# A change to a kernel

A Trainium2 kernel in raw Bass for eight cores. Each change is traced through the code before it is run; then its result is given, and at the end why.

## The inputs

From the reference program:

~~~python
kernel_name = 'mk_macaron_d1_jaxref_1024_1448ea'
def setup_inputs(seed: int = 0):
    np.random.seed(seed)
    _w = jnp.asarray
    def _L0_attn_setup():
        import jax, jax.numpy as jnp
        import numpy as np
        DIM = 1024
        DIM_HEAD = 128
        HEADS = 8
        DIM_INNER = DIM_HEAD * HEADS
        key = jax.random.key(seed)
        k_x, k_qkv, k_out = jax.random.split(key, 3)
        x = jax.random.normal(k_x, (2, 2048, DIM), dtype=jnp.float32)
        gamma = jnp.ones((DIM,), dtype=jnp.float32)
        w_qkv = jax.random.uniform(k_qkv, (DIM_INNER * 3, DIM), dtype=jnp.float32, minval=-1.0, maxval=1.0) / np.sqrt(DIM)
        w_out = jax.random.uniform(k_out, (DIM, DIM_INNER), dtype=jnp.float32, minval=-1.0, maxval=1.0) / np.sqrt(DIM_INNER)
        return {'x': x, 'gamma': gamma, 'w_qkv': w_qkv, 'w_out': w_out}
    _L0_attn_in = _L0_attn_setup()
    def _L0_ffn_setup():
        import jax, jax.numpy as jnp
        import numpy as np
        LORA_DIM = 16
        LORA_TOKEN_INDEX = 1
        B, S, D, H = (4, 2048, 1024, 4096)
        key = jax.random.key(seed)
        ks = jax.random.split(key, 6)
        x = jax.random.normal(ks[0], (B, S, D), dtype=jnp.float32)
        W1 = jax.random.normal(ks[1], (H, D), dtype=jnp.float32) * 0.02
        b1 = jnp.zeros((H,), dtype=jnp.float32)
        W2 = jax.random.normal(ks[2], (D, H), dtype=jnp.float32) * 0.02
        b2 = jnp.zeros((D,), dtype=jnp.float32)
        scale = jnp.asarray(0.001, dtype=jnp.float32)
        return {'x': x, 'W1': W1, 'b1': b1, 'W2': W2, 'b2': b2, 'scale': scale}
    _L0_ffn_in = _L0_ffn_setup()
    _d = {
        "L0_attn_x": _L0_attn_in["x"],
        "L0_attn_gamma": _L0_attn_in["gamma"],
        "L0_attn_w_qkv": _L0_attn_in["w_qkv"],
        "L0_attn_w_out": _L0_attn_in["w_out"],
        "L0_ffn_W1": _L0_ffn_in["W1"],
        "L0_ffn_b1": _L0_ffn_in["b1"],
        "L0_ffn_W2": _L0_ffn_in["W2"],
        "L0_ffn_b2": _L0_ffn_in["b2"],
        "L0_ffn_scale": _L0_ffn_in["scale"],
    }
    _x0 = _d["L0_attn_x"]
    _d["L0_attn_x"] = jax.random.normal(jax.random.fold_in(jax.random.key(seed), 1), (16, 2048, 1024), dtype=_x0.dtype)
    del _x0
    return _d
~~~

## The kernel

This version passes the check below. Parts that the changes do not touch are left out, as marked.

~~~python
import contextlib
import numpy as np
import ml_dtypes
import concourse.bass as bass
import concourse.mybir as mybir
F32 = mybir.dt.float32
BF16 = mybir.dt.bfloat16
AF = mybir.ActivationFunctionType
ALU = mybir.AluOpType
AX = mybir.AxisListType
bfnp = ml_dtypes.bfloat16
DM = 1024
S = 2048
BPC = 2
H = 4096
CC = 8
HC = 32
DH = 128
HEADS = 8
# ... lines 20 to 48 left out
        self.sem, self.step, self.known = sem, step, known
# ... lines 50 to 54 left out
    def at(self, key):
        return self.known[key] if self.known is not None else 1
COMPUTE_SIGS = (
    "sum_mm", "sq_mm", "tr_mm", "even_mm", "h_mm", "m_mm", "proj_mm", "nrm_mm", "s_mm", "rs_mm", "pv_mm", "op_mm",
    "sq", "musq", "lnv", "rstd", "lt_ev", "odd", "gelu", "ev", "proj_ev", "nsq", "bnd_mm", "nmask", "nln", "nsqrt", "exp", "b2h",
    "add", "var", "sub", "xnd", "nmax", "nprod", "nneg", "recip", "hi", "lo", "comb", "take", "oaev", "resa", "wbt", "zero",
    "tsum", "ssum", "rad", "rap", "addp", "xnp",
)
DMA_SIGS = ("ini", "late", "xs0", "xs1", "xs2", "fl0", "fl1", "wc0", "wc1", "wc2", "last") + tuple(
    f"xl{i}" for i in range(8)) + tuple(f"st{i}" for i in range(8)) + tuple(
    f"sp{i}" for i in range(4)) + tuple(f"rl{i}" for i in range(3))
def fresh(st, seq, ti):
    return ti == 0 and not (st == "f1" and seq > 0)
def quads(st, seq, ti, p):
    if ti == 1 and p == 0:
        return [(n, nh) for nh in range(2) for n in range(3)] + [(3, 0), (3, 1)]
    if fresh(st, seq, ti) and p == 0:
        first = [(0, 0), (1, 0), (0, 1), (1, 1)]
    else:
        first = [(0, 0), (0, 1), (1, 0), (1, 1)]
    return first + [(n, nh) for n in range(2, 4) for nh in range(2)]
def next_norms(st, seq, ti):
    if ti == 0:
        return (st, seq, NT), (st, seq, NT + 512)
    if st == "f1":
        return ("at", seq, 0), ("at", seq, 512)
    if seq + 1 < BPC:
        return ("f1", seq + 1, 0), ("f1", seq + 1, 512)
    return None
AT_SLABS = [(hh, n) for hh in range(NHALF) for n in (2, 0, 1)] + [(0, 3), (1, 3)]
FEED = [(seq, st, idx) for seq in range(BPC) for st in ("f1", "f2") for idx in range(16)]
RAW_POS = (0, 1, 2, 0, 1, 0, 2, 1)
SUM_POS = {4: 2, 5: 1, 6: 0, 7: 2}
SUMS = ("S2", "S1", "S3", "S4")
PRODUCTS = ((0, "raw", 0, 0), (1, "raw", 1, 1), (0, "sum", 0, 4), (2, "sum", 1, 3),
            (0, "sum", 2, 5), (2, "sum", 3, 2), (0, "raw", 3, 6))
OUT_OF = ((0, 0), (0, 0), (0, 1), (1, 1), (1, 1), (0, 1), (1, 0))
FINAL_POS = {(0, 0): 1, (0, 1): 5, (1, 0): 6, (1, 1): 4}
NE = 6
def slot_of(st, seq, pos):
    return (pos - seq - (st == "f2")) % 3
def dram_slab(idx):
    p, n = divmod(idx, 8)
    return 2 * n + p if n < 4 else 8 + 4 * p + n - 4
def ev_no(f, ti, p, j, pos):
    return EV_NO[f, ti, p, j, pos]
EVICTED = ((0, 2, 3, 4), (0, 2, 3, 4, 6))
ON_DVE = ((1, 5, 6), (1, 5))
BIASED = (0, 2, 4, 6)
EV_KEYS = [((st, seq), ti, p, j, pos) for seq in range(BPC) for st in ("f1", "f2") for ti in range(2)
           for p in range(2) for j in range(4) for pos in EVICTED[p]]
EV_NO = {key: n for n, key in enumerate(EV_KEYS)}
AHEAD = 3
UNITS = [(h, qb) for h in range(HEADS) for qb in range(4)]
FIRST = [("v", 0, t) for t in range(8)]
FIRST += [(kind, h, nb) for kind in "qk" for h in range(2) for nb in range(2)]
FIRST += [("q", 0, 2), ("k", 0, 2), ("q", 1, 2), ("k", 1, 2)] + [("v", 0, t) for t in range(8, 12)]
FIRST += [("q", 0, 3), ("k", 0, 3)] + [("v", 0, t) for t in range(12, 16)] + [("q", 1, 3), ("k", 1, 3)]
LATER = []
for _h in range(2, HEADS):
    LATER += [(kind, _h, nb) for kind in "qk" for nb in range(4)]
# ... lines 116 to 121 stand in the diff
    def settle(self):
        later = []
        for t, item in sorted(self.due, key=lambda d: d[0]):
            if t <= self.now and not (self.open and item[0] in ("norm", "bound")):
                self.items.append(item)
            else:
                later.append((t, item))
        self.due = later
    def hurry(self, ui):
        self.items += [item for t, item in self.due if item[0] in ("comb", "tail") and item[3] == ui]
        self.due = [d for d in self.due if not (d[1][0] in ("comb", "tail") and d[1][3] == ui)]
    def add(self, item, time):
        self.items.append(item)
        self.now += time
        self.settle()
    def after(self, time, item):
        self.due.append((self.now + time, item))
    def half(self, kind, h, nb, half):
        self.open = half == 0
# ... lines 141 to 156 stand in the diff
        for half in range(2):
            o.half(*group, half)
    later = [group + (half,) for group in LATER for half in range(2)]
    ops = [("op", 0, oc, half) for oc in range(OPS) for half in range(2)]
    scored, g = [], 0
    for ui, (h, qb) in enumerate(UNITS):
        nkt = qb * 4 + 4
        todo = [(ui, kt) for kt in range(len([1 for u, _, _ in scored if u == ui]), nkt)]
        if ui + 1 < len(UNITS):
            todo += [(ui + 1, kt) for kt in range(AHEAD)]
        put = 0
        for kt in range(nkt):
            while todo and len(scored) <= AHEAD:
                u, k = todo.pop(0)
                o.add(("s",) + UNITS[u] + (k, g, u), 0.2)
                scored.append((u, k, g))
                g += 1
            u, k, gi = scored.pop(0)
            assert (u, k) == (ui, kt)
            o.add(("pv", h, qb, kt, gi, ui), 0.25)
            if kt == 1:
                o.hurry(ui - 1)
            if kt % 8 == 7 or kt == nkt - 1:
                o.add(("sum", h, qb, kt // 8, gi, ui), 0.25 * (kt % 8 + 1) / 4)
            while put < (HALVES[h][qb] * (kt + 1) + nkt - 1) // nkt:
                o.half(*(ops if h == HEADS - 1 else later).pop(0))
                put += 1
        if qb > 0:
            o.items.append(("split", h, qb, ui))
            o.after(2.0, ("comb", h, qb, ui))
            o.after(2.0, ("tail", h, qb, ui))
        else:
            o.items.append(("tail", h, qb, ui))
# ... lines 190 to 195 stand in the diff
AT_MEAN = {5: 1024, 9: 1536}
AT_MUSQ = {5: 1024, 9: 1536}
AT_RSTD = {6: 1024, 13: 1536}
SCHED = attn_order()
S_BANK = (0, 1, 2)
SUM_OF = {i[4]: (i[5], i[3] // 8) for i in SCHED if i[0] == "pv"}
RING = 12
LAST_G = {i[5]: i[4] for i in SCHED if i[0] == "pv"}
LAST_PROJ = [i[1:4] for i in SCHED if i[0] == "proj"][-1]
def emit(tables):
    nc = bass.Bass("TRN2", target_bir_lowering=False, dynamic_dma_scratch_size=8192)
    C = host_constants()
    xT = nc.dram_tensor("xT", [BPC, CC, 128, S], F32, kind="ExternalInput").ap()
    outT = nc.dram_tensor("outT", [BPC, CC, 128, S], F32, kind="ExternalOutput").ap()
    wall = nc.dram_tensor("wall", [NSLAB, 128, SLABW], F32, kind="ExternalInput").ap()
    smallh = nc.dram_tensor("smallh", [128, SM_W], F32, kind="ExternalInput").ap()
    kept = nc.dram_tensor("kept", [2 * BPC, 16, 128, SLABW], BF16).ap()
    consts = {k: nc.inline_tensor(v, name=k).ap() for k, v in C.items()}
    with contextlib.ExitStack() as ctx:
        def sb(name, shape, dtype):
            return ctx.enter_context(nc.sbuf_tensor(name, shape, dtype))
        R = sb("R", [128, CC * S], F32)
        arena = sb("arena", [128, HC * NT], BF16)
        xn = sb("xn", [128, CC * S], BF16)
        wb = [sb(f"wb{i}", [128, SLABW], BF16) for i in range(3)]
        tA = sb("tA", [128, 512], F32)
        tB = sb("tB", [128, 512], F32)
        rstd = sb("rstd", [128, 512], F32)
        tC = sb("tC", [128, 512], F32)
        sqt = sb("sqt", [128, 1024], BF16)
        pb = sb("pb", [128, 512 * RING], BF16)
        lt = sb("lt", [128, DM], BF16)
        oddc = [sb(f"oddc{i}", [128, 64], F32) for i in range(2)]
        small = sb("small", [128, SM_W], F32)
        b2half = sb("b2half", [128, CC], F32)
        ident = sb("ident", [128, 128], BF16)
        meanb = sb("meanb", [128, 128], BF16)
        onesb = sb("onesb", [128, 128], BF16)
        meanf = sb("meanf", [128, 128], F32)
        partb = sb("partb", [128, 128], BF16)
        tri = sb("tri", [128, 128], BF16)
        cols = sb("cols", [128, 6], F32)
        nrm = sb("nrm", [128, 2], F32)
        nrd = sb("nrd", [128, 8], F32)
        nrx = sb("nrx", [128, 4], F32)
        negm = sb("negm", [128, HEADS], F32)
        b1c = small[:, SM_B1:SM_B1 + HC]
        gamc = small[:, SM_GAM:SM_GAM + CC]
        scol = small[:, SM_SCALE:SM_SCALE + 1]
        F = [xn[:, 8192 + 4096 * i: 12288 + 4096 * i].bitcast(F32) for i in range(2)]
        nsq = [t[:, 256 * i: 256 * (i + 1)].bitcast(BF16) for t in (tC, rstd) for i in range(2)]
        hi, lo = sqt[:, 0:512], sqt[:, 512:1024]
# ... lines 248 to 258 left out
        def xsl(st, cc, n0, w=512):
# ... lines 260 to 273 left out
        def r_ready(e, st, seq, n0, cc):
            if st == "f1" and seq == 0:
                name = ("xs0", "xs1", "xs2", "xs2")[n0 // 512]
                e.wait_ge(g[name].sem, g[name].at(7 if name == "xs2" else 3))
            elif st == "f1":
                for c in range(CC):
                    e.wait_ge(g[f"xl{c}"].sem, g[f"xl{c}"].at((seq, n0 // NT)))
            elif st == "at":
                added(e, seq, "f1", cc, n0)
# ... lines 283 to 289 left out
        def qcol(h, nb):
            return (QO0 + h * S if h < 5 else V0 + (h - 5) * S) + nb * 512
# ... lines 292 to 295 left out
        def ln_places(st, n0):
            if (st, n0) == ("at", 1536):
                return tB, tA, rstd, 6, 4
            if (st, n0) in (("f1", 0), ("f1", NT), ("at", 0), ("f2", 512), ("f2", NT)):
# ... lines 300 to 307 left out
        def summed_on_dve(st, seq, n0):
            return (st, seq) == ("f1", 0) and n0 < NT or st == "at" and n0 >= NT
        def odd_at(st, seq):
            return oddc[(2 * seq + (st == "f2")) % 2]
        def released(st, seq, ti, p, n):
            f = (st, seq)
            before = (f, ti, p - 1) if p else (f, ti - 1, 1) if ti else (("f2", seq - 1), 1, 1) if st == "f1" else None
# ... lines 315 to 334 left out
        def stored(e, feed, n_over):
            seq, st, idx = feed
            e.wait_ge(g[f"sp{n_over % 4}"].sem, g[f"sp{n_over % 4}"].at((seq, st, n_over)))
        def attn_slab(e, seq, hh, n):
            m = AT_SLABS.index((hh, n))
# ... lines 340 to 342 left out
        def tensor_program(pe):
# ... lines 344 to 348 left out
            def ln_mean(st, seq, n0):
                k = (st, seq, n0)
                src, _, _, b, _ = ln_places(st, n0)
# ... lines 352 to 357 left out
            def ln_square(st, seq, n0, cc):
# ... lines 359 to 362 left out
                pe.wait_ge(g["sq"].sem, g["sq"].at((k, cc)))
# ... lines 364 to 374 left out
            def even_row(feed, half):
                seq, st, idx = feed
                p, n = divmod(idx, 8)
# ... lines 378 to 385 left out
                freed[4] = ("wbt", (feed, half if n >= 4 else 1))
            def weights(st, seq, ti, p, n, half):
                if ti == 0:
                    pe.wait_ge(g["wbt"].sem, g["wbt"].at(((seq, st, 8 * p + n), half)))
# ... lines 390 to 392 left out
            def side(st, seq, ti, p, slot):
# ... lines 394 to 413 left out
                if a[0] == "f1" and a[2] == 0:
                    if slot == 46:
                        turn_tokens("f1", a[1])
                    if slot == 49:
                        even_row((a[1], "f1", 0), 0)
# ... lines 419 to 463 left out
            def start():
                for cc in range(CC):
                    ln_square("f1", 0, 0, cc)
                ln_mean("f1", 0, 0)
                for cc in range(CC):
                    ln_square("f1", 0, 512, cc)
                turn_tokens("f1", 0)
                even_row((0, "f1", 0), 0)
                ln_mean("f1", 0, 512)
            def attn(seq):
                wo = {}
                def out_projection(qb, oc, b, f0, f1):
# ... lines 476 to 479 left out
                    for f8 in range(f0, f1):
# ... lines 481 to 484 left out
                    if f1 == 2 * HPH:
                        m.then_inc(g["op_mm"].sem, g["op_mm"].up((seq, qb, oc)))
                        freed[b] = ("resa", (seq, oc, qb * 512))
                pe.wait_ge(g["late"].sem, g["late"].at("all"))
                turn, scoring, groups = 0, False, 0
                for item in SCHED:
                    what = item[0]
                    if what in ("proj", "op", "norm", "bound"):
                        rot = (6, 7) if scoring else (0, 1, 2)
                        b = rot[turn % len(rot)]
                    if what == "proj":
                        _, kind, h, nb, half = item
                        if half == 0:
# ... lines 498 to 505 left out
                            wt = attn_slab(pe, seq, h // (1 if kind == "v" else 4), "qkv".index(kind))
                            pe.wait_ge(g["xnd"].sem,
                                       g["xnd"].at(("at", seq, (nb // 4 if kind == "v" else nb) * 512, CC - 1)))
                        for cc in range(4 * half, 4 * half + 4):
                            if kind == "v":
                                m = pe.matmul(ps[b][:, :], xsl("at", cc, nb * 128, 128),
                                              wt[:, cc * 512:(cc + 1) * 512], start=(cc == 0), stop=(cc == CC - 1))
                            else:
                                c0 = cc * 512 + (h % 4) * 128
                                m = pe.matmul(ps[b][:, :], wt[:, c0:c0 + 128], xsl("at", cc, nb * 512),
                                              start=(cc == 0), stop=(cc == CC - 1))
                        if half == 1:
                            m.then_inc(g["proj_mm"].sem, g["proj_mm"].up((seq, kind, h, nb)))
                            freed[b] = ("proj_ev", (seq, kind, h, nb))
                            turn += 1
                    elif what == "op":
                        _, _, qb, oc, half = item
# ... lines 523 to 526 left out
                    elif what == "norm":
                        _, kind, h = item
# ... lines 529 to 535 left out
                    elif what == "bound":
                        h = item[1]
# ... lines 538 to 543 left out
                    elif what == "s":
                        _, h, qb, kt, gi, ui = item
# ... lines 546 to 563 left out
                    elif what == "pv":
                        _, h, qb, kt, gi, ui = item
# ... lines 566 to 575 left out
                    elif what == "sum":
                        _, h, qb, batch, gi, ui = item
# ... lines 578 to 592 left out
                    elif what == "comb":
                        _, h, qb, ui = item
# ... lines 595 to 621 left out
            for seq in range(BPC):
                if seq == 0:
                    start()
                ffn("f1", seq)
                attn(seq)
                ffn("f2", seq)
        def scalar_program(act):
            held = {}
            def free(name):
                for s, k in held.get(name, ()):
                    act.wait_ge(g[s].sem, g[s].at(k))
            def ln_square(st, seq, n0, cc):
# ... lines 634 to 637 left out
                act.activation(sqt[:, pr * 512:(pr + 1) * 512], rsl(cc, n0), AF.Square).then_inc(
                    g["sq"].sem, g["sq"].up((k, cc)))
                held[f"sqt{pr}"] = [("sq_mm", (k, cc))]
            def ln_musq(st, seq, n0):
                k = (st, seq, n0)
                _, mus, _, b, _ = ln_places(st, n0)
# ... lines 644 to 647 left out
            def ln_rstd(st, seq, n0):
                k = (st, seq, n0)
                _, mus, dev, _, _ = ln_places(st, n0)
# ... lines 651 to 658 left out
                if (st, n0) != ("at", NT):
                    held["tA"] = last
                    held["rstd"] = last
# ... lines 662 to 664 left out
            def tokens(st, seq):
# ... lines 666 to 674 left out
                held["lt"] = [("even_mm", (last, 1))]
                held[f"odd{(2 * seq + (st == 'f2')) % 2}"] = [("wbt", (last, 1))]
# ... lines 677 to 684 left out
            def ffn(st, seq):
                f = (st, seq)
                for ti in range(2):
                    for p in range(2):
# ... lines 689 to 701 left out
                        for j in range(4):
                            for pos, (bank, _, _, _) in enumerate(PRODUCTS):
# ... lines 704 to 719 left out
            def side(st, seq, ti, p, slot):
# ... lines 721 to 736 left out
                if a[0] == "f1" and a[2] == 0 and slot == 47:
                    tokens("f1", a[1])
            def attn(seq):
                turn, scoring, groups = 0, False, 0
                for item in SCHED:
                    what = item[0]
                    if what == "s" and not scoring:
                        scoring, turn = True, 0
                        for name, pos in (("rad", 5), ("rap", 6)):
                            act.wait_ge(g[name].sem, g[name].at((("f1", seq), 1, 1, 3, pos)))
                    if what == "norm" or what == "bound" or (what == "op" and item[4] == 1):
                        turn += 1
                    if what == "proj" and item[4] == 1:
                        _, kind, h, nb, half = item
# ... lines 751 to 753 left out
                        act.wait_ge(g["proj_mm"].sem, g["proj_mm"].at((seq, kind, h, nb)))
                        if kind == "q":
                            if h >= 5 and nb == 0:
                                act.wait_ge(g["pv_mm"].sem, g["pv_mm"].at((seq, LAST_G[15])))
                            i = act.mul(arena[:, qcol(h, nb):qcol(h, nb) + 512], ps[b][:, :], float(SCALE_ATTN))
                        elif kind == "k":
                            if h >= 3 and nb == 0:
                                act.wait_ge(g["pv_mm"].sem, g["pv_mm"].at((seq, LAST_G[4 * (h - 3) + 3])))
                            i = act.copy(arena[:, kcol(h, nb * 512):kcol(h, nb * 512) + 512], ps[b][:, :])
                        else:
                            i = act.copy(arena[:, vcol(h, nb):vcol(h, nb) + 512], ps[b][:, :])
                        i.then_inc(g["proj_ev"].sem, g["proj_ev"].up((seq, kind, h, nb)))
# ... lines 766 to 774 left out
                    elif what == "root":
                        h = item[1]
# ... lines 777 to 782 left out
                    elif what == "s":
                        _, h, qb, kt, gi, ui = item
# ... lines 785 to 793 left out
                held["rstd"] = [("nrm_mm", (seq, "k", HEADS - 1))]
                held["sqt0"] = held["sqt1"] = [("comb", (seq, 31))]
                front("f2", seq)
            act.wait_ge(g["ini"].sem, g["ini"].at("all"))
            for seq in range(BPC):
                if seq == 0:
                    front("f1", 0)
                    act.mul(b2half[:, :], small[:, SM_B2:SM_B2 + CC], 0.5).then_inc(g["b2h"].sem, g["b2h"].up(0))
                    act.wait_ge(g["b2h"].sem, g["b2h"].at(0))
                ffn("f1", seq)
                attn(seq)
                ffn("f2", seq)
        def vector_program(dve):
            held = {}
            def free(name):
                for s, k in held.get(name, ()):
                    dve.wait_ge(g[s].sem, g[s].at(k))
            def ln_add(st, seq, n0, j):
# ... lines 812 to 815 left out
                if j == 0:
                    if t is tB:
                        free("tB")
                        held["tB"] = [("sum_mm", k)]
# ... lines 820 to 829 left out
            def ln_var(st, seq, n0):
# ... lines 831 to 833 left out
                _, mus, _, _, b = ln_places(st, n0)
                dve.tensor_sub(mus[:, :], ps[b][:, :], mus[:, :]).then_inc(g["var"].sem, g["var"].up(k))
            def ln_one(st, seq, n0, cc):
                k = (st, seq, n0)
                _, _, dev, b, _ = ln_places(st, n0)
# ... lines 839 to 846 left out
                held["tB"] = [("xnp" if on_pool(st, n0) else "xnd", (st, seq, n0, CC - 1))]
                if dev is tC:
                    held["tC"] = held["tB"]
# ... lines 850 to 861 left out
            def make(feed, half):
                seq, st, idx = feed
                p, n = divmod(idx, 8)
                if half == 0 or n >= 4:
                    dve.wait_ge(g["even_mm"].sem, g["even_mm"].at((feed, half)))
                if half == 0:
# ... lines 868 to 871 left out
                    over = {1: 8 * p - 1, 3: 8 * p, 4: 8 * p + 1, 5: 8 * p + 3}.get(n, -1)
                    if over >= 0:
                        stored(dve, feed, over)
# ... lines 875 to 882 left out
                i.then_inc(g["wbt"].sem, g["wbt"].up((feed, half)))
# ... lines 884 to 886 left out
            def weight_sum(f, ti, p, n, what):
# ... lines 888 to 890 left out
                u = SUMS.index(what)
                if what == "S1":
                    if ti == 0:
                        dve.wait_ge(g["wbt"].sem, g["wbt"].at((feed, 1)))
                        stored(dve, feed, 8 * p + (2 if n == 4 else n - 1))
# ... lines 896 to 923 left out
            def residual_add(f, ti, p, j, pos):
                st, seq = f
                oc, nh = 2 * j + OUT_OF[pos][0], OUT_OF[pos][1]
                r = rsl(oc, ti * NT + nh * 512)
                key = (f, ti, p, j, pos)
                if pos in (1, 5):
                    dve.wait_ge(g["rap"].sem, g["rap"].at((f, ti, p, j, {1: 0, 5: 2}[pos])))
                dve.wait_ge(g["m_mm"].sem, g["m_mm"].at(key))
                b = 3 if PRODUCTS[pos][0] == 0 and j % 2 == 1 else PRODUCTS[pos][0]
                dve.scalar_tensor_tensor(r, ps[b][:, :], 0.5, r, ALU.mult, ALU.add).then_inc(
                    g["rad"].sem, g["rad"].up(key))
            def ffn(st, seq):
                f = (st, seq)
                for ti in range(2):
                    norms = next_norms(st, seq, ti)
                    for p in range(2):
                        feed = [(seq, st, 8 * p + n) for n in range(8)] + [(seq, st, 8)]
                        new = ti == 0
                        a, b = norms if norms is not None and p == 1 else (None, None)
                        if ti == 1 and p == 0:
                            ln_apply(st, seq, NT + 512)
                        if new:
                            if p == 0 and fresh(st, seq, ti):
                                if st == "f1":
                                    ln_var(st, seq, 512)
                                make_slab(feed[1])
                                for cc in range(4 if st == "f2" else 0, CC):
                                    ln_one(st, seq, 512, cc)
                            else:
                                make_slab(feed[1])
                            make_slab(feed[2])
                        act_sums(f, ti, p, 0)
                        if new:
                            make_slab(feed[3])
                        act_sums(f, ti, p, 1)
                        if a:
                            ln_var(*a)
                        if new:
                            make_slab(feed[4])
                        act_sums(f, ti, p, 2)
                        weight_sums(f, ti, p, 4)
                        weight_sum(f, ti, p, 4, "S4")
                        act_sums(f, ti, p, 3)
                        if b:
                            ln_var(*b)
                            held["xn"] = [("h_mm", (f, ti, p, 3, 1, 3))]
                        if a and not new:
                            apply = [[(a, c) for c in range(4)], [(a, c) for c in range(4, 8)],
                                     [(b, c) for c in range(4)], [(b, c) for c in range(4, 8)]]
                        elif a:
                            apply = [[], [(a, c) for c in range(3)], [(a, c) for c in range(3, 6)],
                                     [(a, c) for c in range(6, 8)]]
                        else:
                            apply = [[], [], [], []]
                        for j in range(4):
# ... lines 979 to 992 stand in the diff
                                make_slab((a[1], "f1", 0))
                            if new and j < 3:
                                make(feed[5 + j], 1)
                            if new and j == 3 and p == 0:
                                make(feed[8], 1)
                            residual_add(f, ti, p, j, 1)
                            if j < 3:
                                weight_sums(f, ti, p, 5 + j)
                            for k, c in todo[2:]:
                                ln_one(*k, c)
                            if j == 3:
                                residual_add(f, ti, p, j, 5)
                                if p == 0:
                                    residual_add(f, ti, p, j, 6)
            def start():
                ln_sum("f1", 0, 0)
                ln_var("f1", 0, 0)
                ln_apply("f1", 0, 0)
                ln_sum("f1", 0, 512)
                make_slab((0, "f1", 0))
            def attn(seq):
                def residual(qb, oc, b):
                    dve.wait_ge(g["op_mm"].sem, g["op_mm"].at((seq, qb, oc)))
                    dve.tensor_add(rsl(oc, qb * 512), rsl(oc, qb * 512), ps[b][:, :]).then_inc(
                        g["resa"].sem, g["resa"].up((seq, oc, qb * 512)))
                held["xn"] = []
                ln_sum("at", seq, 1024)
                ln_sum("at", seq, 1536)
                ln_var("at", seq, 1024)
                for cc in range(CC):
                    ln_one("at", seq, 1024, cc)
                    if cc == 3:
                        ln_var("at", seq, 1536)
                ln_apply("at", seq, 1536)
                held["nsq"] = [("xnd", ("at", seq, 1536, CC - 1))]
                turn, scoring = 0, False
                for item in SCHED:
                    what = item[0]
                    if what == "s" and not scoring:
                        scoring, turn = True, 0
                    if what in ("op", "norm", "bound"):
                        rot = (6, 7) if scoring else (0, 1, 2)
                        b = rot[turn % len(rot)]
                    if what == "proj":
                        turn += item[4]
                    elif what == "op" and item[4] == 1:
                        turn += 1
                        residual(item[2], item[3], b)
                    elif what == "sq":
                        _, kind, h, nb = item
                        dve.wait_ge(g["proj_ev"].sem, g["proj_ev"].at((seq, kind, h, nb)))
                        if nb == 0:
                            free("nsq")
                            held["nsq"] = [("nrm_mm", (seq, kind, h))]
                        c0 = qcol(h, nb) if kind == "q" else kcol(h, nb * 512)
                        dve.tensor_mul(nsq[nb], arena[:, c0:c0 + 512], arena[:, c0:c0 + 512]).then_inc(
                            g["nsq"].sem, g["nsq"].up((seq, kind, h, nb)))
                    elif what == "norm":
                        _, kind, h = item
                        w = "qk".index(kind)
# ... lines 1053 to 1057 left out
                        if kind == "q" and held.get("nrd"):
                            dve.wait_ge(g["bnd_mm"].sem, g["bnd_mm"].at(held["nrd"]))
                        dve.tensor_scalar_mul(nrd[:, 4 * w:4 * w + 4], cols[:, 2:6], nrm[:, w:w + 1]).then_inc(
                            g["nmask"].sem, g["nmask"].up((seq, kind, h)))
                        held["nrd"] = (seq, h)
                    elif what == "bound":
                        h = item[1]
# ... lines 1065 to 1071 left out
                    elif what == "shift":
                        h = item[1]
# ... lines 1074 to 1078 left out
                    elif what == "split":
                        _, h, qb, ui = item
# ... lines 1081 to 1084 left out
                    elif what == "tail":
                        _, h, qb, ui = item
# ... lines 1087 to 1101 left out
                held["tB"] = [("oaev", (seq, 31))]
                held["tC"] = [("nrm_mm", (seq, "k", HEADS - 1))]
                held["xn"] = [("proj_mm", (seq,) + LAST_PROJ)]
# ... lines 1105 to 1123 left out
            for seq in range(BPC):
                if seq == 0:
                    start()
                ffn("f1", seq)
                attn(seq)
                ffn("f2", seq)
        def gpsimd_program(pool):
            def ln_sum(st, seq, n0, j):
                k = (st, seq, n0)
                t = ln_places(st, n0)[0]
                if j == 0 and st == "f2" and n0 == 0:
                    pool.wait_ge(g["nrm_mm"].sem, g["nrm_mm"].at((seq, "k", HEADS - 1)))
                if j == 0 and st == "f2" and n0 == 512:
                    pool.wait_ge(g["oaev"].sem, g["oaev"].at((seq, 31)))
                if j == 0:
                    r_ready(pool, st, seq, n0, 0)
                r_ready(pool, st, seq, n0, j + 1)
                if j == 0:
                    i = pool.tensor_add(t[:, :], rsl(0, n0), rsl(1, n0))
                else:
                    pool.wait_ge(g["addp"].sem, g["addp"].at((k, j - 1)))
                    i = pool.tensor_add(t[:, :], t[:, :], rsl(j + 1, n0))
                i.then_inc(g["addp"].sem, g["addp"].up((k, j)))
            def ln_scale(st, seq, n0, cc):
                t = ln_temps(st, n0)[cc % 2]
                dev = ln_places(st, n0)[2]
                pool.wait_ge(g["sub"].sem, g["sub"].at(((st, seq, n0), cc)))
                pool.tensor_mul(xsl(st, cc, n0), t[:, :], dev[:, :]).then_inc(
                    g["xnp"].sem, g["xnp"].up((st, seq, n0, cc)))
            def residual_add(f, ti, p, j, pos):
                st, seq = f
                oc, nh = 2 * j + OUT_OF[pos][0], OUT_OF[pos][1]
                r = rsl(oc, ti * NT + nh * 512)
                key = (f, ti, p, j, pos)
                if pos == 4:
                    pool.wait_ge(g["rap"].sem, g["rap"].at((f, ti, p, j, 3)))
                elif p == 1:
                    name, before = {0: ("rad", 1), 2: ("rad", 5), 3: ("rap", 4), 6: ("rad", 6)}[pos]
                    pool.wait_ge(g[name].sem, g[name].at((f, ti, 0, j, before)))
                pool.wait_ge(g["ev"].sem, g["ev"].at(key))
                pool.tensor_add(r, r, evt[ev_no(*key) % NE][:, :]).then_inc(g["rap"].sem, g["rap"].up(key))
            def attn_weights(seq, m):
                slot = slot_of("at", seq, m)
                if m < 3:
                    sig, key = "m_mm", (("f1", seq), 1, 1) + ((2, 5), (3, 6), (3, 5))[m]
                else:
                    sig, key = at_released(seq, m - 3)
                pool.wait_ge(g[sig].sem, g[sig].at(key))
                ld = g[f"wc{slot}"]
                pool.dma_start(wb[slot][:, :], wall[16 + 4 * AT_SLABS[m][0] + AT_SLABS[m][1]],
                               max_dma_last_dim=4096).then_inc(ld.sem, ld.up((seq, m)))
            def store(seq, ti, oc):
                added(pool, seq, "f2", oc, ti * NT)
                added(pool, seq, "f2", oc, ti * NT + 512)
                st = g[f"st{oc}"]
                pool.dma_start(outT[seq][oc][:, ti * NT:(ti + 1) * NT], rsl(oc, ti * NT, NT)).then_inc(
                    st.sem, st.up((seq, ti)))
            def refill(seq, ti, oc):
                st, ld = g[f"st{oc}"], g[f"xl{oc}"]
                pool.wait_ge(st.sem, st.at((seq, ti)))
                pool.dma_start(rsl(oc, ti * NT, NT), xT[seq + 1][oc][:, ti * NT:(ti + 1) * NT]).then_inc(
                    ld.sem, ld.up((seq + 1, ti)))
            def ffn(st, seq):
                f = (st, seq)
                for ti in range(2):
# ... lines 1189 to 1197 stand in the diff
                                    ln_sum(*n, j)
                        apply = [[], [], [], []]
                        if a and on_pool(a[0], a[2]):
                            apply = [[], [(a, c) for c in range(3)], [(a, c) for c in range(3, 6)],
                                     [(a, c) for c in range(6, 8)]]
                        for j in range(4):
                            todo = list(apply[j])
                            for pos in EVICTED[p]:
                                residual_add(f, ti, p, j, pos)
                                if todo:
                                    n, c = todo.pop(0)
                                    ln_scale(*n, c)
                            for n, c in todo:
# ... lines 1211 to 1225 stand in the diff
                for m in range(1, 8):
                    attn_weights(seq, m)
                for n0 in (0, 512):
                    for j in range(7):
                        ln_sum("f2", seq, n0, j)
                ffn("f2", seq)
            for oc in range(CC):
                pool.wait_ge(g[f"st{oc}"].sem, g[f"st{oc}"].n)
        def sync_program(sp):
            R3 = R[:, :].rearrange("p (cc s) -> p cc s", cc=CC)
            def x_block(blk):
                for c in range(4):
                    s = g[f"xs{blk}"]
                    sp.dma_start(R3[:, 2 * c:2 * c + 2, blk * 512:(blk + 1) * 512],
                                 xT[0][2 * c:2 * c + 2, :, blk * 512:(blk + 1) * 512].rearrange(
                                     "c p s -> p c s")).then_inc(s.sem, s.up(c))
            x_block(0)
            ini = g["ini"]
            for dst, src in ((meanb, consts["mean_bf"]), (meanf, consts["mean_f32"]), (cols, consts["cols_f32"]),
                             (ident, consts["ident_bf"]), (small, smallh)):
                sp.dma_start(dst[:, :], src).then_inc(ini.sem, ini.up("all"))
            def keep(feed):
                seq, st, idx = feed
                sp.wait_ge(g["wbt"].sem, g["wbt"].at((feed, 1)))
                sg = g[f"sp{idx % 4}"]
                slot = slot_of(st, seq, RAW_POS[idx % 8])
                sp.dma_start(kept[2 * seq + (st == "f2")][idx], wb[slot][:, :]).then_inc(sg.sem, sg.up(feed))
            def again(seq, st, idx):
# ... lines 1254 to 1262 stand in the diff
            for k, feed in enumerate(FEED):
                seq, st, idx = feed
                if k == 1:
                    x_block(1)
                    late = g["late"]
                    for dst, src in ((onesb, consts["ones_bf"]), (partb, consts["part_bf"]), (tri, consts["tri_bf"])):
                        sp.dma_start(dst[:, :], src).then_inc(late.sem, late.up("all"))
                if 2 <= k < 2 + CC:
                    s = g["xs2"]
                    sp.dma_start(rsl(k - 2, NT, NT), xT[0][k - 2][:, NT:S]).then_inc(s.sem, s.up(k - 2))
                for half in range(2):
                    if k > 0:
                        sp.wait_ge(g["wbt"].sem, g["wbt"].at((FEED[k - 1], half)))
                    if st == "f2" and idx == 0:
                        sp.wait_ge(g["proj_mm"].sem, g["proj_mm"].at((seq,) + LAST_PROJ))
                    ld = g[f"fl{half}"]
                    sp.dma_start(F[half][:, :], wall[dram_slab(idx)][:, half * 2048:(half + 1) * 2048]).then_inc(
                        ld.sem, ld.up(feed))
                if idx > 0:
                    keep(FEED[k - 1])
                if idx == 15:
                    keep(feed)
                    for i in range(16):
                        again(seq, st, i)
            last = g["last"]
            for oc in range(CC):
                for nh in range(2):
                    n0 = NT + nh * 512
                    added(sp, BPC - 1, "f2", oc, n0)
                    sp.dma_start(outT[BPC - 1][oc][:, n0:n0 + 512], rsl(oc, n0)).then_inc(last.sem, last.up((oc, nh)))
            sp.wait_ge(last.sem, last.n)
        with nc.Block() as block:
            block.tensor(tensor_program)
            block.scalar(scalar_program)
            block.vector(vector_program)
            block.gpsimd(gpsimd_program)
            block.sync(sync_program)
        counts = {name: s.seen for name, s in g.items()}
    return nc, counts
def build():
    _, counts = emit({})
    nc, _ = emit(counts)
    return nc
def weight_slabs(w_qkv, w_out, w1, w2):
    f32 = np.float32
    out = np.empty((NSLAB, 128, SLABW), f32)
    out[0:8] = np.asarray(w1, f32).reshape(8, 512, CC, 128).transpose(0, 3, 2, 1).reshape(8, 128, SLABW)
    out[8:16] = np.asarray(w2, f32).reshape(4, 2, 128, 4, 2, 2, 2, 128).transpose(4, 0, 7, 1, 5, 6, 3, 2).reshape(8, 128, SLABW)
    qkv = np.asarray(w_qkv, f32).reshape(3, 2, 512, CC, 128).transpose(1, 0, 4, 3, 2).reshape(2, 3, 128, SLABW)
    wo = np.asarray(w_out, f32).reshape(DM, 2, 4, 128).transpose(1, 3, 2, 0).reshape(2, 128, SLABW)
    for hh in range(NHALF):
        out[16 + hh * 4:19 + hh * 4] = qkv[hh]
        out[19 + hh * 4] = wo[hh]
    return out
def shard_inputs(L0_attn_x, L0_attn_gamma, L0_attn_w_qkv, L0_attn_w_out,
# ... lines 1318 to 1330 left out
    for core in range(x.shape[0] // BPC):
        xs = x[core * BPC:(core + 1) * BPC]
        xTc = np.ascontiguousarray(xs.transpose(0, 2, 1)).reshape(BPC, CC, 128, S)
        maps.append({**com, "xT": xTc})
    return maps
def gather_outputs(results):
    outs = []
    for r in results:
        o = np.asarray(r["outT"]).reshape(BPC, DM, S).transpose(0, 2, 1)
# ... lines 1340 to 1347 left out
~~~

## The check

Each version is built for the chip and then run in the instruction-level simulator with its race detector on. The run must end, and the outputs must be finite and agree with the reference within bounds. A version can fail by a data race, a semaphore race, a deadlock, NaN or inf, wrong values, a read of memory that it has not written, or a refusal by the build. The simulator fills memory that was never written with NaN and refuses most reads of bytes that still belong to an earlier tile.

## Change 1, to the kernel above

~~~diff
--- before.py
+++ after.py
@@ -116,6 +116,9 @@
     LATER += [("v", 1, t) for t in {2: range(2), 3: range(2, 4), 4: range(4, 16)}.get(_h, ())]
 HALVES = [(6, 4, 5, 5)] * 5 + [(6, 3, 4, 3), (6, 3, 3, 0), (0, 0, 6, 10)]
 OPS = sum(HALVES[-1]) // 2
+NORM_AFTER = (3.5, 6, 7, 7, 7, 4.5, 5, 3.5)
+BOUND_AFTER = ((5.5, 7, 8.5), (10, 12, 13.5), (10.5, 12.5, 14), (10.5, 12.5, 14), (10.5, 12.5, 14), (7.5, 8.5, 9.5), (8, 9.5, 10.5),
+               (6, 7.5, 8.5))
 class Order:
     def __init__(self):
         self.items, self.now, self.due, self.open = [], 0.0, [], False
@@ -141,16 +144,15 @@
         self.add(("op" if kind == "op" else "proj", kind, h, nb, half), 1.0)
         if half == 1 and kind in "qk":
             if h >= 2:
-                self.after((4.0, 2.5, 1.5, 1.5)[nb], ("sq", kind, h, nb))
+                self.after((6.0, 4.5, 3.0, 1.5)[nb], ("sq", kind, h, nb))
             elif nb == 3:
                 for i in range(4):
                     self.after(1.5, ("sq", kind, h, i))
             if nb == 3:
-                late = 1.5 if 2 <= h < 5 else 0
-                self.after(3.5 + late, ("norm", kind, h))
+                self.after(NORM_AFTER[h], ("norm", kind, h))
                 if kind == "k":
-                    for t, what in ((5.5, "bound"), (7, "root"), (8.5, "shift")):
-                        self.after(t + 2 * late, (what, h))
+                    for t, what in zip(BOUND_AFTER[h], ("bound", "root", "shift")):
+                        self.after(t, (what, h))
 def attn_order():
     o = Order()
     for group in FIRST:
@@ -190,6 +192,8 @@
     assert not later and not ops and not scored
     o.now += 100
     o.settle()
+    for h in range(HEADS):
+        assert o.items.index(("root", h)) < [i[:4] for i in o.items].index(("s", h, 0, 0))
     return o.items
 AT_SQ_ACT = {g: ((1024, 1536)[g // 4], 2 * (g % 4)) for g in range(8)}
 AT_SQ_PE = {g + 2: v for g, v in AT_SQ_ACT.items()}
@@ -979,14 +983,14 @@
                             todo = list(apply[j])
                             if j > 0:
                                 weight_sum(f, ti, p, 4 + j, "S4")
+                            if j > 0:
+                                residual_add(f, ti, p, j - 1, 5)
+                                if p == 0:
+                                    residual_add(f, ti, p, j - 1, 6)
                             if new and j < 3:
                                 make(feed[5 + j], 0)
                             if new and j == 3 and p == 0:
                                 make(feed[8], 0)
-                            if j > 0:
-                                residual_add(f, ti, p, j - 1, 5)
-                                if p == 0:
-                                    residual_add(f, ti, p, j - 1, 6)
                             for k, c in todo[:2]:
                                 ln_one(*k, c)
                             if j == 3 and a and a[0] == "f1" and a[2] == 0:
@@ -1189,9 +1193,16 @@
                     norms = next_norms(st, seq, ti)
                     for p in range(2):
                         a, b = norms if norms is not None and p == 1 else (None, None)
-                        if st == "f2" and ti == 1 and p == 0 and seq + 1 < BPC:
-                            refill(seq, 0, 6)
-                            refill(seq, 0, 7)
+                        if st == "f2" and ti == 1 and p == 0:
+                            for oc in range(CC):
+                                store(seq, 0, oc)
+                            if seq + 1 < BPC:
+                                for oc in range(CC):
+                                    refill(seq, 0, oc)
+                        if st == "f1" and seq > 0 and ti == 0 and p == 0:
+                            pool.wait_ge(g["wbt"].sem, g["wbt"].at(((seq, "f1", 2), 1)))
+                            for oc in range(CC):
+                                refill(seq - 1, 1, oc)
                         if a:
                             for n in (a, b):
                                 for j in range(7):
@@ -1211,15 +1222,9 @@
                                 ln_scale(*n, c)
                             if a and a[0] == "at" and j == 2:
                                 attn_weights(seq, 0)
-                            if st == "f2" and p == 1 and (seq + 1 < BPC or ti == 0):
+                            if st == "f2" and ti == 1 and p == 1 and seq + 1 < BPC:
                                 store(seq, ti, 2 * j)
                                 store(seq, ti, 2 * j + 1)
-                                if seq + 1 < BPC and j > 0:
-                                    refill(seq, ti, 2 * j - 2)
-                                    refill(seq, ti, 2 * j - 1)
-                if st == "f2" and seq + 1 < BPC:
-                    refill(seq, 1, 6)
-                    refill(seq, 1, 7)
             pool.memset(lt[:, :], 0.0).then_inc(g["zero"].sem, g["zero"].up(0))
             for seq in range(BPC):
                 ffn("f1", seq)
@@ -1254,9 +1259,10 @@
                 p, n = divmod(idx, 8)
                 sig, key = released(st, seq, 1, p, n)
                 sp.wait_ge(g[sig].sem, g[sig].at(key))
-                if idx == 0:
-                    for i in range(12, 16):
-                        stored(sp, (seq, st, i), i)
+                stored(sp, (seq, st, idx), idx)
+                if idx < 3:
+                    over = (13, 15, 14)[idx]
+                    stored(sp, (seq, st, over), over)
                 slot = slot_of(st, seq, RAW_POS[n])
                 ld = g[f"rl{slot}"]
                 sp.dma_start(wb[slot][:, :], kept[2 * seq + (st == "f2")][idx]).then_inc(ld.sem, ld.up((seq, st, idx)))
~~~

### Trace

1. Hunks in order.
 - `NORM_AFTER` and `BOUND_AFTER` are new per-head delay tables.
 - `Order.half` takes its `norm`, `bound`, `root` and `shift` delays from them, and its inline `sq` delays change too. This changes SCHED, which all five programs share, with banks 6/7, `nsq`, `nrd`, `nrx` and `negm` behind it.
 - `attn_order` asserts root(h) before ("s",h,0,0).
 - VectorE `ffn` moves `residual_add(j-1,5)` and `(j-1,6)` ahead of `make(feed,0)`: signals `rad` and `wbt`.
 - GpSimd `ffn` regroups `store` and `refill` (`st0-7`, `xl0-7`, R) and adds a wait on `wbt`.
 - Sync `again` replaces one wait on feeds 12..15 with per-index `sp` waits.

2. Sync: can a reload overwrite a slab that is still being stored? `RAW_POS` makes the last raw slabs of positions 0, 1, 2 n=5, 7, 6, which are feeds 13, 15, 14. `over = (13, 15, 14)[idx]` names exactly those. Feed 12 (position 1) is waited for by VectorE at S1 of n=5, `8 * p + n - 1` = 12. The read of `kept[idx]` follows `stored(sp, (seq, st, idx), idx)`.

3. Can the `sp` waits be met by other increments? Feeds 0, 4, 8, 12 share sp0. VectorE waits for feed 0 while making n=3, and keep(4) waits for `wbt` of feed 4, so 0 has landed before 4 starts. Feeds 1→5 (n=4), 2→6 (S1 of n=4), 3→7 (n=5) and 11→15 (n=5, p=1) go the same way. All 16 are waited for before the next stage's keep. Closed.

4. GpSimd stores: at f2, ti=1, p=0, `store(seq,0,oc)` waits for both 512-column halves via `added`. VectorE's ti=0 residuals need only earlier GpSimd `rap`. `refill` waits for the store's full count, and the f1 sums of the next sequence come later, at p=1, behind `xl`. Ordered.

5. GpSimd's new wait on `wbt` of (1,"f1",2): could it hold something that slab 2 needs? VectorE makes feeds 1 and 2 before `act_sums(f, ti, p, 0)`. The evictions GpSimd would drain belong to products, which follow the n=2 quads. `refill(seq - 1, 1, oc)` loads xT[1], and the stores it waits for were issued in f2 ti=1, p=1. No cycle appears there.

6. VectorE: `residual_add(j-1, 5)` needs product j-1, which uses slab 4+j-1, already made. Whether TensorE's `even_row(feed, 1)`, which needs `wbt` of half 0, comes before that product lies in left-out lines.

7. The schedule. `settle` defers only `norm` and `bound` while `self.open`; `root` and `shift` are not deferred. Question: can `bound` be held long enough for `root` or `shift` to overtake it? `add` advances 0.2 per s, 0.25 per pv, 1.0 per half, and 0.5 for a sum of eight.

8. Heads 2 to 4: the last k half is the 16th of a 20-half unit, the first of qb 3, whose halves fall at kt 0, 3, 6, 9, 12. From T: half 0 ends at 2.35, half 1 at 4.7, half 0 at 7.55 (open), half 1 at 9.9. `norm` (7) is deferred to 9.9. `bound` (10.5) settles at 10.55, after the s of kt 14; root and shift come later. Good order.

9. Head 5: LATER has 20+20+40 halves before it, so its k half is number 96, again first of qb 3 (head 4). `bound` is due at 7.5, but 7.55 is open, so it waits until 9.9. `root` (8.5) settles at 8.65, ahead of bound. `shift` (9.5) settles at 9.9, sorted after bound. ScalarE merely stalls at root while TensorE and VectorE reach bound. Harmless, but it shows the mechanism.

10. Head 6: its last k half is number 112. Head 5's unit `(6, 3, 4, 3)` starts at 100 and ends its quarters at 106, 109, 113, 116, so 112 is the third half of qb 2, at kt 6. From T:
 - kt 7 with its sum 0.95; kt 8 1.4; kt 9 1.85; half 113 (half 0) 2.85; kt 10 and 11 with the sum of four (0.25) 4.0.
 - qb 3 has three halves: (3(kt+1)+15)//16 steps at kt 0, 5, 10. kt 0 4.45, half 114 closes at 5.45, and `norm` (5) settles.
 - kt 1..5 reach 7.7. Half 115 is half 0, so `open` is true and the clock goes to 8.7. `bound` (8) is due and deferred.
 - kt 6 9.15; kt 7 pv 9.6: `root` (9.5) is appended. Sum 10.1. kt 8 s 10.3, pv 10.55: `shift` (10.5) is appended.
 - kt 9 11.0; kt 10 11.45; half 116 ends at 12.45 and closes, and only now is `bound` appended.
SCHED therefore holds root(6), shift(6), bound(6). The new assert does not notice: it checks only root against s.

11. Was the old order safe here? Old delays 5.5, 7, 8.5: after the close at 5.45 the next s is at 5.65, so bound settled there, before root. The new 8 falls into the open window.

12. Consequence. VectorE walks SCHED in order and has branches for both "shift" and "bound"; ScalarE has "root". The bodies are partly left out, but the signals (`bnd_mm`, then `nprod`, then ScalarE's `nln`/`nsqrt`, then `nneg`) give the chain: bound produces the product, root takes its root, shift negates it. VectorE at shift(6) waits for ScalarE's root(6), which waits for VectorE's bound(6), standing behind shift(6) in the same queue. The Trainium skill (PSUM page) says the VectorE and ScalarE queues are strict FIFO, so neither can step past. Keys come from the table of the first emission, so a wait on a later increment builds quietly.

13. Forecast: storage and sync hunks look ordered; the even-row order stays unseen. The head-6 inversion is fixed at build time and occurs on every schedule, in the first sequence's attention. TensorE then starves on scores and the run stops. The expected failure is a deadlock; the doubt left is the unprinted bodies of root and shift.

Verdict before the run: it deadlocks (chance of passing: 8 in 100).

### Result

The version deadlocked.

~~~text
DeadlockException: Deadlock detected!
simulate(): machine quiescent with 5 timeline(s) still parked — deadlock:
  Core 0: ACT waits for DVE, DVE waits for ACT.
  Core 0: ACT is stuck at I-18852 (EventSemaphore, just before kernel.py:782): nprod (Sem133) is 12 and must be >= 14. DVE I-23933 (TensorReduce, kernel.py:1071) would add 1, but comes 3 instructions after I-23930, where DVE is stuck; 19 more instructions would add to it.
  Core 0: DVE is stuck at I-23930 (EventSemaphore, just before kernel.py:1081): nsqrt (Sem125) is 6 and must be >= 7. ACT I-18855 (Activation, kernel.py:785) would add 1, but comes 3 instructions after I-18852, where ACT is stuck; 9 more instructions would add to it.
  Core 0: PL is stuck at I-27553 (EventSemaphore, just before kernel.py:1177): proj_mm (Sem106) is 90 and must be >= 92. PE I-5235 (Matmult, kernel.py:519) would add 1, but comes 52 instructions after I-5183, where PE is stuck; 101 more instructions would add to it.
  Core 0: SP is stuck at I-29002 (EventSemaphore, just before kernel.py:1285): proj_mm (Sem106) is 90 and must be >= 96. PE I-5235 (Matmult, kernel.py:519) would add 1, but comes 52 instructions after I-5183, where PE is stuck; 101 more instructions would add to it.
  Core 0: PE is stuck at I-5183 (EventSemaphore, just before kernel.py:562): exp (Sem126) is 235 and must be >= 236. ACT I-18858 (Activation, kernel.py:796) would add 1, but comes 6 instructions after I-18852, where ACT is stuck; 404 more instructions would add to it.
~~~

## Trying a fix

Step 10 found this fault. Six heads give `nprod` 12 and `nsqrt` 6: ScalarE at root(6) needs 14, VectorE at shift(6) needs 7, and bound(6) stands behind that shift. Holding `root` and `shift` through the same open window keeps due order, also for head 5 of step 9.

~~~diff
--- before.py
+++ after.py
@@ -126,5 +126,5 @@
         later = []
         for t, item in sorted(self.due, key=lambda d: d[0]):
-            if t <= self.now and not (self.open and item[0] in ("norm", "bound")):
+            if t <= self.now and not (self.open and item[0] in ("norm", "bound", "root", "shift")):
                 self.items.append(item)
             else:
~~~

All three items of a head now pass one gate in sorted due time, so bound precedes root and root precedes shift. Head 6 gets them at 12.45 and head 5 at 9.9, both before kt 13 adds the next head's first score, so the assert holds. The positions of bound and its banks stay. The first f1 already ran with the moved residual adds. The risk is the f2 stores, refills and reloads, which have not yet run. Chance of passing: 84 in 100.

The patched version passed the check.

The pass confirms the order bound, root, shift in the simulator, and the `f2` stores, refills and reloads met no fault with it; it was not run on a chip. The patch cures the fault, but the gate also holds `root` and `shift` where bound is already placed: root of heads 2 to 4 moves from 13.2 to 14.2. The delay tables stay. No other printed place needs mending.

## Why change 1 failed

The deciding rule comes from the code: SCHED is one list, and its order is the program order of each engine that walks it. Its order and the waits must not close a cycle: here VectorE's shift needs ScalarE's root, and root needs VectorE's bound, so bound must precede shift. Root ahead of bound is not by itself a deadlock: for head 5 it only stalled ScalarE. By the Trainium skill's strict FIFO queues a chip would hang too (not run).

The trace in hindsight. The forecast was right, by the true cause. Steps 10 and 12 decided it; 4.0, 5.45, 7.7, 8.7, 9.6, 10.55 and 12.45 recount exactly, as do the times in steps 8 and 9.

Step 1 says too much with "which all five programs share": only the TensorE, ScalarE and VectorE programs walk SCHED. The printed GpSimd and Sync programs have no loop over it, and Sync takes only `LAST_PROJ` from it. One loose phrase, step 13: "TensorE then starves on scores". PE makes the scores and stops in its "s" branch, waiting for `exp`, which ACT would raise.

Step 9's harmless head 5 is borne out, since the run got past it. Step 12 inferred the chain from signal names because the bodies are left out; the message confirms `nprod` and `nsqrt`. Step 6's even-row doubt rested on left-out lines; the patched version keeps that reordering, so the simulator met no fault there. Heads 0, 1 and 7 were not run by hand in the trace.

To carry over. When delays in a build-time schedule change and only some items of a dependent chain can be held back, replay the clock for each head and check that the order and the waits close no cycle. An assert on root against s does not cover bound before shift. Holding the whole chain behind one gate, as the patch does, is a simple way to keep its order.
